# A change to a kernel

A Trainium2 kernel in raw Bass. Each change is traced through the code before it is run; then its result is given, and at the end why.

## The inputs

From the reference program:

~~~python
kernel_name = 'mk_flamingo_gated_d1_seqx_r8_9343a5'
~~~

The reference program's inputs, by name, type and shape:

~~~text
x: float32 [8, 128, 512]
ctx_4096: float32 [8, 128, 512]
mask_BxSxS2_ff1: float32 [8, 128, 128]
g_xattn: float32 [1]
g_ffn: float32 [1]
L0_xattn_wq: float32 [512, 4096]
L0_xattn_wk: float32 [512, 1024]
L0_xattn_wv: float32 [512, 1024]
L0_xattn_wo: float32 [4096, 512]
L0_ffn_W_gate: float32 [1376, 512]
L0_ffn_W_up: float32 [1376, 512]
L0_ffn_W_down: float32 [512, 1376]
~~~

## The kernel

This version passes the check below. Parts that the changes do not touch are left out, as marked.

~~~python
from contextlib import ExitStack
import concourse.bass as bass
from concourse import mybir
P = 128
F32 = mybir.dt.float32
F32R = mybir.dt.float32r
ALU = mybir.AluOpType
ACT = mybir.ActivationFunctionType
AX_X = mybir.AxisListType.X
LN_EPS = 1e-5
MASKED = -1e9
NO_BOUND = 3e38
WARM = 8
RING = 7
AHEAD = 5
BLK = 32
P_SLOTS = 4
WO_SLOTS = 6
AHEAD_GATE = 4
PAST = 5
def gated_cross_attention_block(
    nc: bass.Bass,
# ... lines 23 to 34 left out
):
    B, S, DM = x.shape
    KC = DM // P
    G = wk.shape[0]
    HPG = wo.shape[1]
    FC = w_ffn.shape[0]
    HALF = B // 2
    ROWS = HALF * S
    UNITS = G * B
    PAIRS = G // 2
# ... lines 45 to 49 left out
    def rope_units(g, b):
        if g + 1 == G:
            return []
        half, h = b // HALF, b % HALF
        units = [(g + 1, half, 0)] if h == 0 else []
        return units + [(g + 1, half, 1 + h)]
    def slot_of(n):
        return (n // B, n % B) if n < UNITS else None
    def units_in(u):
        at = slot_of(u + AHEAD - 3)
        return rope_units(*at) if at else []
    def later_weights(u):
        g, b = slot_of(u)
        return [("o", g, 2), ("o", g, 3)] if b == 0 and g >= 1 else []
    def first_weights(u):
        g, b = slot_of(u)
        out = []
        at = slot_of(u + AHEAD - 3)
        if at:
            gr, br = at
            if br == 0 and gr + 1 < G:
                out += [("q", gr + 1, 3)]
            if br >= 5 and gr + 2 < G:
                out += ([("k", gr + 2, 0)] if br == 5 else []) + [("q", gr + 2, br - 5)]
        if b in (1, 2) and g % 2 == 0 and g // 2 + 1 < PAIRS:
            out += [("v", g // 2 + 1, b - 1)]
        if b in (5, 7) and g + 1 < G:
            out += [("o", g + 1, (b - 5) // 2)]
        if 1 <= b <= 3 and g == G - 1:
            out += [[("first", 0, 0), ("first", 1, 0), ("down", 0, 0)][b - 1]]
        return out
    def slot_weights(u):
        return first_weights(u) + later_weights(u)
    bridge_weights = [("first", 2, 0), ("gate", 0, 0), ("up", 0, 0), ("first", 3, 0), ("first", 4, 0)]
    def step_weights(f):
        out = [("gate", f + 1, 0), ("up", f + 1, 0)] if f + 1 < FC else []
        out += [("first", f + AHEAD_GATE + 1, 0)] if f + AHEAD_GATE + 1 < FC else []
        return out + [("down", f + 1, 0)]
    def down_of(n):
        if n in (FC - 1, FC):
            return (1, 0) if n == FC - 1 else (0, FC - 1)
        return n // FC, n % FC
# ... lines 92 to 104 left out
    with ExitStack() as ctx:
        def sb(name, shape, dt=F32):
            return ctx.enter_context(nc.sbuf_tensor(name, shape, dt))
        def sem(name):
            return ctx.enter_context(nc.semaphore(name))
        xn_hi = sb("xn_hi", [P, 2, KC, ROWS], F32R)
        xn_lo = sb("xn_lo", [P, 2, KC, ROWS], F32R)
# ... lines 112 to 131 left out
        bound = sb("bound", [P, B, S])
# ... lines 133 to 135 left out
        swap = sb("swap", [P, 2, ROWS])
# ... lines 137 to 155 left out
        p_scratch = nc.dram_tensor("p_scratch", (P_SLOTS, P, HPG * P), F32, kind="Internal").ap()
        bank = [ctx.enter_context(nc.psum_tensor(f"bank{n}", [P, 512], F32)) for n in range(8)]
# ... lines 158 to 167 left out
        HB = 2 * P
        flat_hi = c_hi[:, :, :, :].rearrange("p a k r -> p (a k r)")
        flat_lo = c_lo[:, :, :, :].rearrange("p a k r -> p (a k r)")
        SIDE = 2 * DM
        SIDE_COLS = DM // 2 + 2 * DM
        STORE = SIDE + 2 * SIDE_COLS
        t23_hi = wq_hi[:, :, :].rearrange("p (t k) r -> p t k r", t=2)
        t23_lo = wq_lo[:, :, :].rearrange("p (t k) r -> p t k r", t=2)
        t4_hi, t4_lo = wo_hi[:, 2:4, :], wo_lo[:, 2:4, :]
# ... lines 177 to 180 left out
        def hidden_store(v, o, k, t, flat):
            rows = v[:, :, :].rearrange("p (n b) r -> p n (b r)", n=4)
            return ([rows[:, n, :] for n in range(4)] + [o[:, n, :] for n in (0, 1, 4, 5)]
                    + [k[:, :], t[:, :], flat[:, STORE:STORE + DM]])
        late_hi = hidden_store(v_hi, wo_hi, wk_hi, pt_hi, flat_hi)
        late_lo = hidden_store(v_lo, wo_lo, wk_lo, pt_lo, flat_lo)
        x_half = q_rot[:, 1, :, :]
        x_late = q_rot[:, 0, 2:4, :]
        t_sums = bound[:, :, :].rearrange("p b s -> p (b s)")
        s_sums = k_rot[:, :, :].rearrange("p a r -> p (a r)")
        p_first = [prob[:, n, :, :].rearrange("p h k -> p (h k)") for n in range(2)]
        p_first += [pt_raw[:, 0, :], pt_raw[:, 1, :], turned[:, :]]
# ... lines 193 to 219 left out
        xl_done, x_raw_ok, xh_hi_ok, xh_lo_ok = (
            sem(n) for n in ("xl_done", "x_raw_ok", "xh_hi_ok", "xh_lo_ok"))
        t_ok, xt_hi_ok, xt_lo_ok, t_hi_ok, t_lo_ok = (
            sem(n) for n in ("t_ok", "xt_hi_ok", "xt_lo_ok", "t_hi_ok", "t_lo_ok"))
        s_ok = sem("s_ok")
        p1_done, p2_done, p3_done, p4_done, p5_done, p6_done, p7_done = (sem(f"p{n}_done") for n in range(1, 8))
# ... lines 226 to 232 left out
        C_DVE = (0, 2, 5)
        C_POOL = tuple(b for b in range(B) if b not in C_DVE)
        def f32(ap):
            return ap.bitcast(F32)
        def part(t, b):
            return t[:, b // HALF, :, (b % HALF) * P:(b % HALF + 1) * P]
        def c_raw(b):
            return q_rot[:, b // HALF, b % HALF, :]
        def chunks(ap):
            return ap.rearrange("p (k r) -> p k r", k=KC)
        def heads(ap):
            return ap.rearrange("p (h r) -> p h r", h=HPG)
        def by_quarter(ap):
            return ap.rearrange("p (h i q) -> p i h q", h=HPG, q=BLK)
        def quarters(ap):
            return ap.rearrange("p (i h q) -> p i h q", h=HPG, q=BLK)
        def over_heads(ap):
            return ap.unsqueeze(1).broadcast_to([P, HPG, P])
        def rotated(unit):
            g, half, j = unit
            return k_rot[:, half, :] if j == 0 else q_rot[:, half, j - 1, :]
        def v_cols(g):
            return slice((g % 2) * P, (g % 2 + 1) * P)
        def weight(blk, hi):
            kind, n, m = blk
            if kind == "q":
                return (wq_hi if hi else wq_lo)[:, m, :]
            if kind == "k":
                return (wk_hi if hi else wk_lo)[:, :]
            if kind == "v":
                return (wv_hi if hi else wv_lo)[:, 2 * m:2 * m + 2, :].rearrange("p k r -> p (k r)")
            if kind == "o":
                return (wo_hi if hi else wo_lo)[:, (n * HPG + m) % WO_SLOTS, :]
            if kind == "down":
                return (wd_hi if hi else wd_lo)[:, n % 2 * DM:(n % 2 + 1) * DM]
            at = {"first": n % 2 * DM, "up": SIDE + n % 2 * SIDE_COLS, "gate": SIDE + n % 2 * SIDE_COLS + HB}[kind]
            return (flat_hi if hi else flat_lo)[:, at:at + {"first": DM, "up": HB, "gate": 2 * DM}[kind]]
        def sum_at(f, n):
            at = SIDE + f % 2 * SIDE_COLS + n * HB
            return slice(at, at + HB)
        def weight_split(blk):
            if blk in dve_blocks:
                return w_lo_dve_ok, dve_blocks.index(blk) + 1
            return w_lo_ok, pool_blocks.index(blk) + 1
        block = ctx.enter_context(nc.Block())
        @block.sync
        def _(sp):
            def load_c(b):
                sp.dma_start(c_raw(b), ctx_t[b].rearrange("p k r -> p (k r)")).then_inc(c_in[b], 16)
            def load_x(b):
                sp.dma_start(acc[:, b, :], x[b]).then_inc(x_in[b], 16)
# ... lines 284 to 300 left out
            def put_probs(u):
                n = u % P_SLOTS
                sp.wait_ge(turned_ok, u + 1)
                if u >= P_SLOTS:
                    sp.wait_ge(p_in[n], 16 * 4 * (u // P_SLOTS))
                sp.dma_start(p_scratch[n], turned[:, :]).then_inc(p_out[n], 16)
            def fetch_probs(u):
                n = u % P_SLOTS
                sp.wait_ge(p_out[n], 16 * (u // P_SLOTS + 1))
                if u >= 2:
                    sp.wait_ge(pt_lo_ok, u - 1)
                placed = p_scratch[n].rearrange("(i a) (k y) -> k a i y", a=BLK, k=4)
                for k in range(4):
                    to = pt_raw[k * BLK:(k + 1) * BLK, u % 2, :].rearrange("a (i y) -> a i y", i=4)
                    sp.dma_start(to, placed[k]).then_inc(p_in[n], 16)
            def store(b):
                sp.wait_ge(y_ok, b + 1)
                sp.dma_start(out[b], acc[:, b, :]).then_inc(out_stored, 16)
# ... lines 319 to 332 left out
            for b in range(HALF, B):
                load_x(b)
            sp.dma_start(bound[:, :, :], mask).then_inc(mask_in, 16)
            sp.dma_start(gate_in[:, :], gates).then_inc(gates_in, 16)
            for h in range(HPG):
# ... lines 338 to 375 left out
        def _(pe):
            def product(out_ps, lhs, rhs, first=True, last=True):
                (lh, ll), (rh, rl) = lhs, rhs
                pe.matmul(out_ps, lh, rh, start=first, stop=False)
                pe.matmul(out_ps, lh, rl, start=False, stop=False)
                return pe.matmul(out_ps, ll, rh, start=False, stop=last)
            def weights_ready(blk):
                pe.wait_ge(*weight_split(blk))
            def context_ready(b):
                if b in C_DVE:
                    pe.wait_ge(c_lo_dve_ok, C_DVE.index(b) + 1)
                else:
                    pe.wait_ge(c_lo_ok, C_POOL.index(b) + 1)
            def keep_clock(products):
                for _ in range(products):
                    pe.matmul(bank[3][:, 0:P], idn[:, :], idn[:, :], start=True, stop=True)
            def transpose_x(b, rows, ps):
                for k in range(KC):
                    mm = pe.transpose(ps[:, k * P:(k + 1) * P], rows[:, b % 2, k * P:(k + 1) * P], idn[:, :])
                return mm
            def first_transpose_x(b):
                pe.wait_ge(ln_rows, b + 1)
                if b >= 2:
                    pe.wait_ge(xn_lo_ok, b - 1)
                transpose_x(b, rows_first, ps_x_first[b % 2]).then_inc(xt_done, 1)
            def last_transpose_x(b):
                pe.wait_ge(ln_rows, B + b + 1)
                if 2 <= b < HALF:
                    pe.wait_ge(x_raw_ok, b - 1)
                elif b in (HALF, HALF + 1):
                    pe.wait_ge(exp_ok, UNITS - HALF - 1 + b)
                elif b >= HALF + 2:
                    pe.wait_ge(x_raw_ok, b - HALF + 1)
                transpose_x(b, rows_last, ps_x_last[b]).then_inc(xl_done, 1)
# ... lines 410 to 451 left out
            def weigh_values(u):
                g, b = u // B, u % B
                pe.wait_ge(pt_lo_ok, u + 1)
                pe.wait_ge(v_lo_ok, g // 2 * B + b + 1)
                if u >= 1:
                    pe.wait_ge(ot_lo_ok, u)
                product(ps_o[:, :], (v_hi[:, b, v_cols(g)], v_lo[:, b, v_cols(g)]),
                        (pt_hi[:, :], pt_lo[:, :])).then_inc(o_done, 1)
            def project_out(u):
                pe.wait_ge(ot_lo_ok, u + 1)
                if u >= 1:
                    pe.wait_ge(acc_ok, u)
                for h in range(HPG):
                    w = ("o", u // B, h)
                    weights_ready(w)
                    c = slice(h * P, (h + 1) * P)
                    product(ps_wo[:, :], (ot_hi[:, u % 2, c], ot_lo[:, u % 2, c]), (weight(w, True), weight(w, False)),
                            h == 0, h == HPG - 1).then_inc(wo_done, 1)
            def block_product(ps, a_cols, b_of):
                for k in range(2):
                    c = slice(a_cols.start + k * P, a_cols.start + (k + 1) * P)
                    mm = product(ps[:, :], (flat_hi[:, c], flat_lo[:, c]),
                                 (b_of[0][:, k, :], b_of[1][:, k, :]), k == 0, k == 1)
                return mm
# ... lines 476 to 482 left out
            def p1(f):
                weights_ready(("first", f, 0))
                if f == 0:
                    pe.wait_ge(xh_lo_ok, HALF)
                if f >= 2:
                    pe.wait_ge(c11_ok, f - 1 if f < AHEAD_GATE else f)
                at = f % 2 * DM
                block_product(ps_1[f], slice(at, at + HB), b11).then_inc(p1_done, 1)
            def p2(f):
                pe.wait_ge(p1_ok, f + 1)
                at = f % 2 * DM + HB
                block_product(ps_1[f], slice(at, at + HB), b21).then_inc(p2_done, 1)
            def p6(f):
                weights_ready(("up", f, 0))
                if f == 0:
                    pe.wait_ge(t_lo_ok, 2 * HALF)
                else:
                    pe.wait_ge(c21_ok, f)
                block_product(ps_64, sum_at(f, 2), t2).then_inc(p6_done, 1)
            def p5(f):
                if f == 0:
                    pe.wait_ge(xt_lo_ok, HALF)
                else:
                    pe.wait_ge(c12_ok, f)
                block_product(ps_53, sum_at(f, 1), t1).then_inc(p5_done, 1)
            def p7(f):
                if f == 0:
                    pe.wait_ge(c11_ok, AHEAD_GATE)
                else:
                    pe.wait_ge(u3_ok, f)
                block_product(ps_7, sum_at(f, 3), t3).then_inc(p7_done, 1)
            def p4(f):
                pe.wait_ge(u2_ok, f + 1)
                block_product(ps_64, sum_at(f, 0), t4).then_inc(p4_done, 1)
            def p3(f):
                pe.wait_ge(c22_ok, f + 1)
                block_product(ps_53, sum_at(f, 4), b22).then_inc(p3_done, 1)
            def down(n):
                half, f = down_of(n)
                if half == 0:
# ... lines 523 to 577 left out
            for u in range(UNITS):
# ... lines 579 to 586 left out
                for unit in units_in(u):
                    project_rope(unit)
                if g == G - 1 and 3 <= b <= 6:
                    last_transpose_x(b - 3)
                if g == G - 1 and b == 7:
                    p1(0)
            project_out(UNITS - 1)
            p1(1)
            p2(0)
            last_transpose_x(4)
            p2(1)
            last_transpose_x(5)
            p1(2)
            last_transpose_x(6)
            p2(2)
            last_transpose_x(7)
            p1(3)
            p2(3)
            for f in range(FC):
                p6(f)
# ... lines 607 to 619 left out
        def _(act):
            def split_c(b):
                act.wait_ge(c_in[b], 16)
                act.activation(part(c_hi, b), chunks(c_raw(b)), ACT.Copy).then_inc(c_hi_ok, 1)
            def split_w(blk):
                n = block_no[blk]
                kind, i, m = blk
                act.wait_ge(w_in[n % RING], 16 * (n // RING + 1))
                if kind == "v" and i >= 1:
                    act.wait_ge(v_done, i * B)
                elif kind == "k" and i >= 1:
                    act.wait_ge(rope_done, rope_no[(i - 1, 1, 0)] + 1)
                elif kind == "q" and i >= 1:
                    act.wait_ge(rope_done, rope_no[(i - 1, 1, 1 + m)] + 1)
                elif kind == "o" and i * HPG + m >= WO_SLOTS:
                    before = i * HPG + m - WO_SLOTS
                    act.wait_ge(wo_done, (before // HPG * B + B - 1) * HPG + before % HPG + 1)
                elif kind in ("first", "up", "gate") and i < 2:
                    act.wait_ge(rope_done, rope_no[(G - 1, 1, 0)] + 1)
                elif kind == "first":
                    act.wait_ge(p2_done, i - 1)
                elif kind == "up":
                    act.wait_ge(p4_done, i - 1)
                elif kind == "gate":
                    act.wait_ge(p3_done, i - 1)
                elif kind == "down" and i < 2:
                    act.wait_ge(v_done, PAIRS * B)
                elif kind == "down" and i - 2 == FC:
                    act.wait_ge(y_done, HALF)
                elif kind == "down":
                    act.wait_ge(dn_done, i - 1 if i - 2 < FC else i - 2)
                src = raw[:, n % RING, :]
                if kind == "up":
                    src = src[:, HB:DM]
                elif kind == "gate":
                    act.wait_ge(s_ok, 4 * (i + 1))
                    src = s_sums
                act.activation(weight(blk, True), src, ACT.Copy).then_inc(w_hi_ok, 1)
            def take_xn(b, total, ps):
                act.wait_ge(xt_done, total + 1)
                act.activation(part(xn_hi, b), chunks(ps[:, :]), ACT.Copy).then_inc(xn_hi_ok, 1)
            def first_row(b):
                act.wait_ge(ln_shift, b // HALF + 1)
                if b >= 2:
                    act.wait_ge(xt_done, b - 1)
                act.activation(rows_first[:, b % 2, :], acc[:, b, :], ACT.Identity,
                               bias=shift[:, b:b + 1], scale=rstd[:, b:b + 1]).then_inc(ln_rows, 1)
            def last_row(b):
                act.wait_ge(ln_shift, 2 + b + 1)
                if b >= 2:
                    act.wait_ge(xl_done, b - 1)
                act.activation(rows_last[:, b % 2, :], acc[:, b, :], ACT.Identity,
                               bias=shift[:, b:b + 1], scale=rstd[:, b:b + 1]).then_inc(ln_rows, 1)
            def first_xn(b):
                take_xn(b, b, ps_x_first[b % 2])
            def take_x_half(b):
                act.wait_ge(xl_done, b + 1)
                act.activation(x_half[:, b, :], ps_x_last[b][:, :], ACT.Copy).then_inc(x_raw_ok, 1)
                act.wait_ge(x_raw_ok, b + 1)
                act.activation(part(xn_hi, b), chunks(x_half[:, b, :]), ACT.Copy).then_inc(xh_hi_ok, 1)
            def take_x_late(n):
                act.wait_ge(xl_done, HALF + n + 1)
                if n >= 2:
                    act.wait_ge(xt_lo_ok, n - 1)
                act.activation(x_late[:, n % 2, :], ps_x_last[HALF + n][:, :], ACT.Copy).then_inc(x_raw_ok, 1)
            def t_high(n):
                c = slice(n * P, (n + 1) * P)
                act.wait_ge(t_ok, 4 * n + 2)
                act.activation(part(xn_hi, HALF + n), chunks(x_late[:, n % 2, :]), ACT.Copy).then_inc(xt_hi_ok, 1)
                act.wait_ge(t_ok, 4 * n + 4)
                act.activation(t23_hi[:, :, :, c], t_sums[:, 0:DM].rearrange("p (t k r) -> p t k r", t=2, k=2),
                               ACT.Copy).then_inc(t_hi_ok, 1)
                act.activation(t4_hi[:, :, c], t_sums[:, DM:DM + HB].rearrange("p (k r) -> p k r", k=2),
                               ACT.Copy).then_inc(t_hi_ok, 1)
            def swap_halves(unit):
                n = rope_no[unit]
                ps = ps_rope[n % 2]
                act.wait_ge(rope_done, n + 1)
                if n >= 2:
                    act.wait_ge(sin_ok, n - 1)
                act.activation(swap[0:P // 2, n % 2, :], ps[P // 2:P, :], ACT.Copy)
                act.activation(swap[P // 2:P, n % 2, :], ps[0:P // 2, :], ACT.Copy).then_inc(swap_ok, 1)
            def take_v(pair, b):
                n = pair * B + b
                ps = ps_v_first[b % 4] if pair == 0 else ps_v
                act.wait_ge(v_done, n + 1)
                act.activation(v_hi[:, b, :], ps[:, 0:2 * P], ACT.Copy).then_inc(v_hi_ok, 1)
            def exponentials(u):
                act.wait_ge(s_max_ok, u + 1)
                if u >= 2:
                    act.wait_ge(turned_ok, u - 1)
                for h in range(HPG):
                    e = act.activation(prob[:, u % 2, h, :], ps_s[u % 2][:, h * P:(h + 1) * P], ACT.Exp,
                                       bias=nmax[:, u % 4, h:h + 1], scale=-1.0, accum_out=rsum[:, u % 4, h:h + 1])
                e.then_inc(exp_ok, 1)
            def normalise(u):
                act.wait_ge(rinv_ok, u + 1)
                for h in range(HPG):
                    p1 = prob[:, u % 2, h, :]
                    e = act.activation(p1, p1, ACT.Copy, scale=rinv[:, u % 4, h:h + 1])
                e.then_inc(prob_ok, 1)
            def take_probs(u):
                act.wait_ge(p_in[u % P_SLOTS], 16 * 4 * (u // P_SLOTS + 1))
                if u >= 1:
                    act.wait_ge(o_done, u)
                act.activation(pt_hi[:, :], pt_raw[:, u % 2, :], ACT.Copy).then_inc(pt_hi_ok, 1)
            def take_outputs(u):
                act.wait_ge(o_done, u + 1)
                act.activation(by_quarter(ot_hi[:, u % 2, :]), quarters(ps_o[:, :]), ACT.Copy).then_inc(ot_hi_ok, 1)
# ... lines 729 to 766 left out
            act.wait_ge(bound_cmp, 1)
            act.activation(bound[:, :, :], bound[:, :, :], ACT.Copy, scale=-NO_BOUND, bias=-MASKED).then_inc(bound_ok, 1)
            swap_halves((0, 0, 2))
            first_xn(4)
# ... lines 771 to 802 left out
            for u in range(UNITS):
                g, b = slot_of(u)
                take_outputs(u)
                if u + 1 < UNITS:
                    take_probs(u + 1)
                for blk in first_weights(u):
                    split_w(blk)
                if u + AHEAD - 1 < UNITS:
                    exponentials(u + AHEAD - 1)
                for blk in later_weights(u):
                    split_w(blk)
                if u + AHEAD - 1 < UNITS - HALF:
                    normalise(u + AHEAD - 1)
                if g % 2 == 1 and g // 2 + 1 < PAIRS:
                    take_v(g // 2 + 1, b)
                if g == G - 1 and 2 <= b <= 5:
                    last_row(b - 2)
                for unit in units_in(u):
                    swap_halves(unit)
                if g == G - 1 and 3 <= b <= 6:
                    take_x_half(b - 3)
            def take_p1(f):
                act.wait_ge(p1_done, f + 1)
                if f >= PAST:
                    act.wait_ge(c11_ok, f - PAST + 1)
                    act.wait_ge(u2_ok, f - PAST + 1)
                act.activation(p_first[f % PAST], ps_1[f][:, :], ACT.Copy).then_inc(p1_ok, 1)
            def early_silu(f):
                act.wait_ge(c11_ok, f + 1)
                act.activation(silu_early[f % PAST], silu_early[f % PAST], ACT.Silu).then_inc(silu_early_ok, 1)
            def late_silu(f):
                act.wait_ge(c12_ok, f + 1)
                if f >= 1:
                    act.wait_ge(hid_late_ok, f)
                act.activation(silu_late, c12, ACT.Silu).then_inc(silu_late_ok, 1)
            def early_high(f):
                act.wait_ge(hid_early_ok, f + 1)
                if f >= 2:
                    act.wait_ge(dn_done, f - 1)
                act.activation(hid_hi[f % 2], hid_early, ACT.Copy).then_inc(hid_hi_ok, 1)
            def late_high(f):
                act.wait_ge(hid_late_ok, f + 1)
                act.activation(late_hi[f], hid_late, ACT.Copy).then_inc(late_hi_ok, 1)
            take_p1(0)
            last_row(4)
            last_row(5)
            take_p1(1)
            early_silu(0)
            split_w(("first", 2, 0))
            take_x_late(0)
            split_w(("gate", 0, 0))
            split_w(("up", 0, 0))
            early_silu(1)
            split_w(("first", 3, 0))
            last_row(6)
            take_x_late(1)
            t_high(0)
            take_p1(2)
            last_row(7)
            take_x_late(2)
            t_high(1)
            early_silu(2)
            split_w(("first", 4, 0))
            take_x_late(3)
            t_high(2)
            take_p1(3)
            t_high(3)
            early_silu(3)
            for f in range(FC):
                if f >= 1:
# ... lines 873 to 891 left out
        def _(dve):
            def sub(out_lo, whole, hi):
                return dve.tensor_tensor(out_lo, whole, f32(hi), ALU.subtract)
            def split_c(b):
                dve.wait_ge(c_hi_ok, b + 1)
                sub(part(c_lo, b), chunks(c_raw(b)), part(c_hi, b)).then_inc(c_lo_dve_ok, 1)
            def split_w(blk):
                n = block_no[blk]
                dve.wait_ge(w_hi_ok, n + 1)
                sub(weight(blk, False), raw[:, n % RING, :], weight(blk, True)).then_inc(w_lo_dve_ok, 1)
            def ln_stat(b, total):
                if total < B:
                    dve.wait_ge(x_in[b], 16)
                else:
                    dve.wait_ge(acc_ok, UNITS - B + b + 1)
                dve.bn_stats(stats[:, b, :], acc[:, b, :]).then_inc(ln_stats, 1)
            def ln_moments(b, total):
                dve.wait_ge(ln_stats, total + 1)
                dve.bn_aggr(meanvar[:, b, :], stats[:, b, :]).then_inc(ln_aggr, 1)
            def ln_add_eps(b0, b1, aggregated):
                dve.wait_ge(ln_aggr, aggregated)
                dve.tensor_scalar(minus_mean[:, b0:b1], meanvar[:, b0:b1, 0], -1.0, None, ALU.mult)
                dve.tensor_scalar(vareps[:, b0:b1], meanvar[:, b0:b1, 1], LN_EPS, None, ALU.add).then_inc(ln_var, 1)
            def split_xn(b, total, ps):
                dve.wait_ge(xn_hi_ok, total + 1)
                sub(part(xn_lo, b), chunks(ps[:, :]), part(xn_hi, b)).then_inc(xn_lo_ok, 1)
            def first_xn(b):
                split_xn(b, b, ps_x_first[b % 2])
            def t_parts(n):
                late = x_late[:, n % 2, :]
                dve.wait_ge(x_raw_ok, HALF + n + 1)
                if n >= 1:
                    dve.wait_ge(t_lo_ok, 2 * n)
                dve.tensor_tensor(t_sums[:, HB:DM], late[:, HB:DM], late[:, 0:HB], ALU.subtract).then_inc(t_ok, 1)
                dve.wait_ge(t_ok, 4 * n + 1)
                dve.tensor_tensor(late[:, 0:HB], late[:, 0:HB], x_half[:, n, 0:HB], ALU.subtract).then_inc(t_ok, 1)
                dve.wait_ge(t_ok, 4 * n + 2)
                dve.tensor_tensor(t_sums[:, 0:HB], late[:, HB:DM], late[:, 0:HB], ALU.subtract).then_inc(t_ok, 1)
                dve.wait_ge(t_ok, 4 * n + 3)
                dve.tensor_tensor(t_sums[:, DM:DM + HB], x_half[:, n, HB:DM], t_sums[:, 0:HB],
                                  ALU.subtract).then_inc(t_ok, 1)
            def t_low(n):
                c = slice(n * P, (n + 1) * P)
                dve.wait_ge(t_hi_ok, 2 * n + 1)
                sub(t23_lo[:, :, :, c], t_sums[:, 0:DM].rearrange("p (t k r) -> p t k r", t=2, k=2),
                    t23_hi[:, :, :, c]).then_inc(t_lo_ok, 1)
                dve.wait_ge(t_hi_ok, 2 * n + 2)
                sub(t4_lo[:, :, c], t_sums[:, DM:DM + HB].rearrange("p (k r) -> p k r", k=2),
                    t4_hi[:, :, c]).then_inc(t_lo_ok, 1)
            def weight_sums(f):
                up, gate = block_no[("up", f, 0)], block_no[("gate", f, 0)]
                dve.wait_ge(w_in[up % RING], 16 * (up // RING + 1))
                dve.wait_ge(w_in[gate % RING], 16 * (gate // RING + 1))
                if f >= 1:
                    dve.wait_ge(*weight_split(("gate", f - 1, 0)))
                u, g = raw[:, up % RING, :], raw[:, gate % RING, :]
                s1, s2, s3, s4 = (s_sums[:, n * HB:(n + 1) * HB] for n in range(4))
                dve.tensor_tensor(s1, u[:, 0:HB], u[:, HB:DM], ALU.add).then_inc(s_ok, 1)
                dve.tensor_tensor(s3, g[:, 0:HB], u[:, 0:HB], ALU.subtract).then_inc(s_ok, 1)
                dve.wait_ge(s_ok, 4 * f + 1)
                dve.tensor_tensor(s2, s1, g[:, 0:HB], ALU.subtract).then_inc(s_ok, 1)
                dve.wait_ge(s_ok, 4 * f + 3)
                dve.tensor_tensor(s4, g[:, HB:DM], s2, ALU.subtract).then_inc(s_ok, 1)
            def rope_cos(unit):
                n = rope_no[unit]
                dve.wait_ge(swap_ok, n + 1)
                if n >= 2:
                    dve.wait_ge(rot_ok, n - 1)
                dve.tensor_tensor(heads(rope_c[:, n % 2, :]), heads(ps_rope[n % 2][:, :]),
                                  over_heads(cos_k if unit[2] == 0 else cos_q), ALU.mult).then_inc(cos_ok, 1)
            def rope_sin(unit):
                n = rope_no[unit]
                dve.tensor_tensor(heads(rope_s[:, n % 2, :]), heads(swap[:, n % 2, :]),
                                  over_heads(sin_k if unit[2] == 0 else sin_q), ALU.mult).then_inc(sin_ok, 1)
            def rotate(unit):
                rope_cos(unit)
                rope_sin(unit)
            def split_v(pair, b):
                n = pair * B + b
                ps = ps_v_first[b % 4] if pair == 0 else ps_v
                dve.wait_ge(v_hi_ok, n + 1)
                sub(v_lo[:, b, :], ps[:, 0:2 * P], v_hi[:, b, :]).then_inc(v_lo_ok, 1)
            def row_max(u):
                ps = ps_s[u % 2]
                dve.wait_ge(s_done, u + 1)
                dve.tensor_tensor(heads(ps[:, :]), heads(ps[:, :]), over_heads(bound[:, u % B, :]),
                                  ALU.max).then_inc(s_bound_ok, 1)
                dve.wait_ge(s_bound_ok, u + 1)
                dve.tensor_reduce(nmax[:, u % 4, :], heads(ps[:, :]), AX_X, ALU.min).then_inc(s_max_ok, 1)
            def invert_sums(u):
                dve.wait_ge(exp_ok, u + 1)
                dve.reciprocal(rinv[:, u % 4, :], rsum[:, u % 4, :]).then_inc(rinv_ok, 1)
            def turn_probs(u):
                dve.wait_ge(prob_ok, u + 1)
                if u >= 1:
                    dve.wait_ge(p_out[(u - 1) % P_SLOTS], 16 * ((u - 1) // P_SLOTS + 1))
                dve.transpose(turned[:, :].rearrange("p (k h q) -> p h k q", h=HPG, q=BLK),
                              prob[:, u % 2, :, :].rearrange("p h (k q) -> p h k q", q=BLK)).then_inc(turned_ok, 1)
            def split_outputs(u):
                dve.wait_ge(ot_hi_ok, u + 1)
                sub(by_quarter(ot_lo[:, u % 2, :]), quarters(ps_o[:, :]), by_quarter(ot_hi[:, u % 2, :])).then_inc(ot_lo_ok, 1)
            def add_out(u):
                dve.wait_ge(wo_done, HPG * (u + 1))
                b = u % B
                dve.scalar_tensor_tensor(out=acc[:, b, :], in0=ps_wo[:, :], scalar=gate_tanh[:, 0:1],
                                         in1=acc[:, b, :], op0=ALU.mult, op1=ALU.add).then_inc(acc_ok, 1)
# ... lines 998 to 1030 left out
            dve.wait_ge(mask_in, 16)
            dve.tensor_scalar(bound[:, :, :], bound[:, :, :], 0.0, None, ALU.not_equal).then_inc(bound_cmp, 1)
            rotate((0, 1, 0))
            rotate((0, 0, 1))
# ... lines 1035 to 1066 left out
            for u in range(UNITS):
# ... lines 1068 to 1077 left out
                if u + AHEAD < UNITS:
                    row_max(u + AHEAD)
                if g == G - 1 and b >= 1:
                    ln_moments(b - 1, B + b - 1)
                if g % 2 == 1 and g // 2 + 1 < PAIRS:
                    split_v(g // 2 + 1, b)
                for unit in units_in(u):
                    rotate(unit)
            def early_gate(f):
                dve.wait_ge(p2_done, f + 1)
                if f >= PAST:
                    dve.wait_ge(hid_early_ok, f - PAST + 1)
                dve.tensor_tensor(silu_early[f % PAST], ps_1[f][:, :], p_first[f % PAST], ALU.add).then_inc(c11_ok, 1)
            def second_u(f):
                dve.wait_ge(p6_done, f + 1)
                if f >= 1:
                    dve.wait_ge(u3_ok, f)
                dve.tensor_tensor(u2, ps_64[:, :], p_first[f % PAST], ALU.add).then_inc(u2_ok, 1)
            def fourth_u(f):
                dve.wait_ge(u2_ok, f + 1)
                dve.wait_ge(p5_done, f + 1)
                if f >= 1:
                    dve.wait_ge(c12_ok, f)
                dve.tensor_tensor(u4, ps_53[:, :], u2, ALU.add).then_inc(u4_ok, 1)
            def third_u(f):
                dve.wait_ge(p7_done, f + 1)
                if f >= 1:
                    dve.wait_ge(c21_ok, f)
                dve.tensor_tensor(u3, ps_7[:, :], u2, ALU.add).then_inc(u3_ok, 1)
            def late_up(f):
                dve.wait_ge(u3_ok, f + 1)
                if f >= 2:
                    dve.wait_ge(hid_late_ok, f - 1)
                dve.tensor_tensor(c22[f % 2], ps_53[:, :], u3, ALU.add).then_inc(c22_ok, 1)
# ... lines 1112 to 1121 left out
            def early_low(f):
                dve.wait_ge(hid_hi_ok, f + 1)
                sub(hid_lo[f % 2], hid_early, hid_hi[f % 2]).then_inc(hid_lo_ok, 1)
            def late_gate(f):
                dve.wait_ge(p3_done, f + 1)
                dve.wait_ge(u4_ok, f + 1)
                if f >= 1:
                    dve.wait_ge(silu_late_ok, f)
                dve.tensor_tensor(c12, ps_53[:, :], u4, ALU.add).then_inc(c12_ok, 1)
            def late_hidden(f):
                dve.wait_ge(silu_late_ok, f + 1)
                dve.wait_ge(c22_ok, f + 1)
                if f >= 1:
                    dve.wait_ge(late_lo_ok, f)
                dve.tensor_tensor(hid_late, silu_late, c22[f % 2], ALU.mult).then_inc(hid_late_ok, 1)
            def late_low(f):
                dve.wait_ge(late_hi_ok, f + 1)
                sub(late_lo[f], hid_late, late_hi[f]).then_inc(late_lo_ok, 1)
            def add_y(b):
                dve.wait_ge(y_done, b + 1)
                dve.scalar_tensor_tensor(out=acc[:, b, :], in0=ps_y[b // HALF][b % HALF][:, :], scalar=gate_tanh[:, 1:2],
                                         in1=acc[:, b, :], op0=ALU.mult, op1=ALU.add).then_inc(y_ok, 1)
            add_out(UNITS - 1)
            ln_stat(B - 1, 2 * B - 1)
            ln_moments(B - 1, 2 * B - 1)
            early_gate(0)
            weight_sums(0)
            t_parts(0)
            early_gate(1)
            t_low(0)
            t_parts(1)
            t_low(1)
            t_parts(2)
            early_gate(2)
            t_low(2)
            t_parts(3)
            t_low(3)
            early_gate(3)
            for f in range(FC):
# ... lines 1161 to 1180 left out
        def _(pool):
            def sub(out_lo, whole, hi):
                return pool.tensor_tensor(out_lo, whole, f32(hi), ALU.subtract)
            def split_c(b):
                pool.wait_ge(c_hi_ok, b + 1)
                sub(part(c_lo, b), chunks(c_raw(b)), part(c_hi, b)).then_inc(c_lo_ok, 1)
            def split_w(blk):
                n = block_no[blk]
                pool.wait_ge(w_hi_ok, n + 1)
                src = {"up": raw[:, n % RING, HB:DM], "gate": s_sums}.get(blk[0], raw[:, n % RING, :])
                sub(weight(blk, False), src, weight(blk, True)).then_inc(w_lo_ok, 1)
            def ln_scale(b0, b1, count):
                pool.wait_ge(ln_var, count)
                pool.tensor_tensor(rstd[:, b0:b1], vareps[:, b0:b1], minus_half[:, b0:b1],
                                   ALU.pow).then_inc(ln_rstd, 1)
                pool.wait_ge(ln_rstd, count)
                pool.tensor_tensor(shift[:, b0:b1], minus_mean[:, b0:b1], rstd[:, b0:b1],
                                   ALU.mult).then_inc(ln_shift, 1)
            def ln_last(b):
                pool.wait_ge(ln_aggr, B + b + 1)
                pool.tensor_scalar(minus_mean[:, b:b + 1], meanvar[:, b:b + 1, 0], -1.0, None, ALU.mult)
                pool.tensor_scalar(vareps[:, b:b + 1], meanvar[:, b:b + 1, 1], LN_EPS, None, ALU.add).then_inc(ln_var, 1)
                ln_scale(b, b + 1, 2 + b + 1)
            def rotate(unit):
                n = rope_no[unit]
                pool.wait_ge(cos_ok, n + 1)
                pool.wait_ge(sin_ok, n + 1)
                pool.tensor_tensor(rotated(unit), rope_c[:, n % 2, :], rope_s[:, n % 2, :], ALU.add).then_inc(rot_ok, 1)
            def normalise(u):
                pool.wait_ge(rinv_ok, u + 1)
                p4 = prob[:, u % 2, :, :]
                pool.tensor_tensor(p4, p4, rinv[:, u % 4, :].unsqueeze(2).broadcast_to([P, HPG, P]),
                                   ALU.mult).then_inc(prob_ok, 1)
            def x_half_low(b):
                pool.wait_ge(xh_hi_ok, b + 1)
                sub(part(xn_lo, b), chunks(x_half[:, b, :]), part(xn_hi, b)).then_inc(xh_lo_ok, 1)
            def xt_low(n):
                pool.wait_ge(xt_hi_ok, n + 1)
                sub(part(xn_lo, HALF + n), chunks(x_late[:, n % 2, :]), part(xn_hi, HALF + n)).then_inc(xt_lo_ok, 1)
            def split_probs(u):
                pool.wait_ge(pt_hi_ok, u + 1)
                sub(pt_lo[:, :], pt_raw[:, u % 2, :], pt_hi[:, :]).then_inc(pt_lo_ok, 1)
            pool.memset(minus_half[:, :], -0.5).then_inc(half_ok, 1)
            pool.wait_ge(half_ok, 1)
            split_c(1)
            split_c(3)
# ... lines 1227 to 1252 left out
            for u in range(UNITS):
                g, b = slot_of(u)
                if u + 1 < UNITS:
                    split_probs(u + 1)
                if UNITS - HALF <= u + AHEAD - 1 < UNITS:
                    normalise(u + AHEAD - 1)
                for blk in slot_weights(u):
                    split_w(blk)
                if g == G - 1 and b >= 1:
                    ln_last(b - 1)
                for unit in units_in(u):
                    rotate(unit)
                if g == G - 1 and 3 <= b <= 6:
                    x_half_low(b - 3)
            ln_last(B - 1)
            split_w(("first", 2, 0))
            split_w(("gate", 0, 0))
            split_w(("up", 0, 0))
            split_w(("first", 3, 0))
            xt_low(0)
            xt_low(1)
            split_w(("first", 4, 0))
            xt_low(2)
            xt_low(3)
# ... lines 1277 to 1281 left out
def rope_tables(n_rows, dim, np):
    inv_freq = 1.0 / np.float32(10000.0) ** (np.arange(0, dim, 2, dtype=np.float32) / np.float32(dim))
    ang = np.arange(n_rows, dtype=np.float32)[:, None] * inv_freq[None, :].astype(np.float32)
    cos, sin = np.cos(ang), np.sin(ang)
    cos = np.concatenate([cos, cos], axis=1)
    sin = np.concatenate([-sin, sin], axis=1)
    by = -1.0 / np.sqrt(np.float64(dim))
    return np.stack([cos.T * by, sin.T * by, cos.T, sin.T]).astype(np.float32)
def kernel(x, ctx_4096, mask_BxSxS2_ff1, g_xattn, g_ffn, L0_xattn_wq, L0_xattn_wk, L0_xattn_wv, L0_xattn_wo,
# ... lines 1291 to 1297 left out
    B, S, DM = x.shape
    KC, G = DM // P, wk.shape[1] // P
    HPG = wq.shape[1] // (G * P)
    F = w_gate.shape[0]
    FC = -(-F // P)
    pad = FC * P - F
    def kcols(w, heads):
        return w.reshape(KC, P, G, heads, P).transpose(2, 3, 1, 0, 4).reshape(G, heads, P, KC * P)
    def chunked(w):
        return np.pad(w, ((0, pad), (0, 0))).reshape(FC, P, KC, P).transpose(0, 3, 2, 1).reshape(FC, P, KC * P)
    wv_pairs = wv.reshape(2, KC // 2, P, G // 2, 2 * P).transpose(3, 0, 2, 1, 4).reshape(G // 2, 2, P, KC * P)
    down = np.pad(w_down.T, ((0, pad), (0, 0))).reshape(FC, P, DM)
# ... lines 1310 to 1326 left out
    ins = [nc.dram_tensor(n, a.shape, mybir.dt.from_np(a.dtype), kind="ExternalInput").ap() for n, a in arrays.items()]
    out = nc.dram_tensor("out_0", (B, S, DM), F32, kind="ExternalOutput").ap()
# ... lines 1329 to 1332 left out
~~~

## The check

Each version is built for the chip and then run in the instruction-level simulator with its race detector on. The run must end, and the outputs must be finite and agree with the reference within bounds. A version can fail by a data race, a semaphore race, a deadlock, NaN or inf, wrong values, a read of memory that it has not written, or a refusal by the build. The simulator fills memory that was never written with NaN and refuses most reads of bytes that still belong to an earlier tile.

## Change 1, to the kernel above

~~~diff
--- before.py
+++ after.py
@@ -75,12 +75,13 @@
             out += [("v", g // 2 + 1, b - 1)]
         if b in (5, 7) and g + 1 < G:
             out += [("o", g + 1, (b - 5) // 2)]
-        if 1 <= b <= 3 and g == G - 1:
-            out += [[("first", 0, 0), ("first", 1, 0), ("down", 0, 0)][b - 1]]
+        if g == G - 1:
+            out += {1: [("first", 0, 0)], 2: [("first", 1, 0)], 4: [("first", 2, 0)], 5: [("first", 3, 0)],
+                    6: [("gate", 0, 0), ("up", 0, 0)], 7: [("down", 0, 0)]}.get(b, [])
         return out
     def slot_weights(u):
         return first_weights(u) + later_weights(u)
-    bridge_weights = [("first", 2, 0), ("gate", 0, 0), ("up", 0, 0), ("first", 3, 0), ("first", 4, 0)]
+    bridge_weights = [("first", 4, 0)]
     def step_weights(f):
         out = [("gate", f + 1, 0), ("up", f + 1, 0)] if f + 1 < FC else []
         out += [("first", f + AHEAD_GATE + 1, 0)] if f + AHEAD_GATE + 1 < FC else []
@@ -253,6 +254,8 @@
             return k_rot[:, half, :] if j == 0 else q_rot[:, half, j - 1, :]
         def v_cols(g):
             return slice((g % 2) * P, (g % 2 + 1) * P)
+        def first_at(f):
+            return SIDE + SIDE_COLS + (f - 2) * DM if f in (2, 3) else f % 2 * DM
         def weight(blk, hi):
             kind, n, m = blk
             if kind == "q":
@@ -265,7 +268,7 @@
                 return (wo_hi if hi else wo_lo)[:, (n * HPG + m) % WO_SLOTS, :]
             if kind == "down":
                 return (wd_hi if hi else wd_lo)[:, n % 2 * DM:(n % 2 + 1) * DM]
-            at = {"first": n % 2 * DM, "up": SIDE + n % 2 * SIDE_COLS, "gate": SIDE + n % 2 * SIDE_COLS + HB}[kind]
+            at = {"first": first_at(n), "up": SIDE + n % 2 * SIDE_COLS, "gate": SIDE + n % 2 * SIDE_COLS + HB}[kind]
             return (flat_hi if hi else flat_lo)[:, at:at + {"first": DM, "up": HB, "gate": 2 * DM}[kind]]
         def sum_at(f, n):
             at = SIDE + f % 2 * SIDE_COLS + n * HB
@@ -486,11 +489,11 @@
                     pe.wait_ge(xh_lo_ok, HALF)
                 if f >= 2:
                     pe.wait_ge(c11_ok, f - 1 if f < AHEAD_GATE else f)
-                at = f % 2 * DM
+                at = first_at(f)
                 block_product(ps_1[f], slice(at, at + HB), b11).then_inc(p1_done, 1)
             def p2(f):
                 pe.wait_ge(p1_ok, f + 1)
-                at = f % 2 * DM + HB
+                at = first_at(f) + HB
                 block_product(ps_1[f], slice(at, at + HB), b21).then_inc(p2_done, 1)
             def p6(f):
                 weights_ready(("up", f, 0))
@@ -590,16 +593,16 @@
                     last_transpose_x(b - 3)
                 if g == G - 1 and b == 7:
                     p1(0)
+                    last_transpose_x(4)
             project_out(UNITS - 1)
+            last_transpose_x(5)
+            p2(0)
             p1(1)
-            p2(0)
-            last_transpose_x(4)
+            last_transpose_x(6)
+            p1(2)
             p2(1)
-            last_transpose_x(5)
-            p1(2)
-            last_transpose_x(6)
+            last_transpose_x(7)
             p2(2)
-            last_transpose_x(7)
             p1(3)
             p2(3)
             for f in range(FC):
@@ -634,10 +637,12 @@
                 elif kind == "o" and i * HPG + m >= WO_SLOTS:
                     before = i * HPG + m - WO_SLOTS
                     act.wait_ge(wo_done, (before // HPG * B + B - 1) * HPG + before % HPG + 1)
-                elif kind in ("first", "up", "gate") and i < 2:
+                elif kind == "first" and i < AHEAD_GATE or kind in ("up", "gate") and i == 0:
                     act.wait_ge(rope_done, rope_no[(G - 1, 1, 0)] + 1)
+                elif kind in ("up", "gate") and i == 1:
+                    act.wait_ge(p2_done, AHEAD_GATE)
                 elif kind == "first":
-                    act.wait_ge(p2_done, i - 1)
+                    act.wait_ge(p2_done, i - 3 if i < AHEAD_GATE + 2 else i - 1)
                 elif kind == "up":
                     act.wait_ge(p4_done, i - 1)
                 elif kind == "gate":
@@ -805,8 +810,9 @@
                 take_outputs(u)
                 if u + 1 < UNITS:
                     take_probs(u + 1)
-                for blk in first_weights(u):
-                    split_w(blk)
+                if g < G - 1:
+                    for blk in first_weights(u):
+                        split_w(blk)
                 if u + AHEAD - 1 < UNITS:
                     exponentials(u + AHEAD - 1)
                 for blk in later_weights(u):
@@ -815,12 +821,18 @@
                     normalise(u + AHEAD - 1)
                 if g % 2 == 1 and g // 2 + 1 < PAIRS:
                     take_v(g // 2 + 1, b)
-                if g == G - 1 and 2 <= b <= 5:
-                    last_row(b - 2)
                 for unit in units_in(u):
                     swap_halves(unit)
-                if g == G - 1 and 3 <= b <= 6:
-                    take_x_half(b - 3)
+                if g == G - 1:
+                    if b >= 4:
+                        take_x_half(b - 4)
+                    if 2 <= b <= 5:
+                        last_row(b - 2)
+                    if b == 7:
+                        last_row(4)
+                        last_row(5)
+                    for blk in first_weights(u):
+                        split_w(blk)
             def take_p1(f):
                 act.wait_ge(p1_done, f + 1)
                 if f >= PAST:
@@ -844,27 +856,21 @@
                 act.wait_ge(hid_late_ok, f + 1)
                 act.activation(late_hi[f], hid_late, ACT.Copy).then_inc(late_hi_ok, 1)
             take_p1(0)
-            last_row(4)
-            last_row(5)
-            take_p1(1)
-            early_silu(0)
-            split_w(("first", 2, 0))
             take_x_late(0)
-            split_w(("gate", 0, 0))
-            split_w(("up", 0, 0))
-            early_silu(1)
-            split_w(("first", 3, 0))
             last_row(6)
             take_x_late(1)
             t_high(0)
-            take_p1(2)
             last_row(7)
+            take_p1(1)
+            early_silu(0)
+            split_w(("first", 4, 0))
             take_x_late(2)
             t_high(1)
+            take_p1(2)
+            take_x_late(3)
+            early_silu(1)
+            t_high(2)
             early_silu(2)
-            split_w(("first", 4, 0))
-            take_x_late(3)
-            t_high(2)
             take_p1(3)
             t_high(3)
             early_silu(3)
@@ -938,6 +944,9 @@
                 dve.wait_ge(t_hi_ok, 2 * n + 2)
                 sub(t4_lo[:, :, c], t_sums[:, DM:DM + HB].rearrange("p (k r) -> p k r", k=2),
                     t4_hi[:, :, c]).then_inc(t_lo_ok, 1)
+            def x_half_low(b):
+                dve.wait_ge(xh_hi_ok, b + 1)
+                sub(part(xn_lo, b), chunks(x_half[:, b, :]), part(xn_hi, b)).then_inc(xh_lo_ok, 1)
             def weight_sums(f):
                 up, gate = block_no[("up", f, 0)], block_no[("gate", f, 0)]
                 dve.wait_ge(w_in[up % RING], 16 * (up // RING + 1))
@@ -1079,6 +1088,10 @@
                     row_max(u + AHEAD)
                 if g == G - 1 and b >= 1:
                     ln_moments(b - 1, B + b - 1)
+                if g == G - 1 and b >= 4:
+                    x_half_low(b - 4)
+                if g == G - 1 and b == 5:
+                    weight_sums(0)
                 if g % 2 == 1 and g // 2 + 1 < PAIRS:
                     split_v(g // 2 + 1, b)
                 for unit in units_in(u):
@@ -1141,20 +1154,19 @@
                 dve.wait_ge(y_done, b + 1)
                 dve.scalar_tensor_tensor(out=acc[:, b, :], in0=ps_y[b // HALF][b % HALF][:, :], scalar=gate_tanh[:, 1:2],
                                          in1=acc[:, b, :], op0=ALU.mult, op1=ALU.add).then_inc(y_ok, 1)
+            t_parts(0)
             add_out(UNITS - 1)
             ln_stat(B - 1, 2 * B - 1)
             ln_moments(B - 1, 2 * B - 1)
+            t_parts(1)
             early_gate(0)
-            weight_sums(0)
-            t_parts(0)
+            t_low(0)
+            t_parts(2)
+            t_low(1)
             early_gate(1)
-            t_low(0)
-            t_parts(1)
-            t_low(1)
-            t_parts(2)
+            t_parts(3)
+            t_low(2)
             early_gate(2)
-            t_low(2)
-            t_parts(3)
             t_low(3)
             early_gate(3)
             for f in range(FC):
@@ -1211,9 +1223,6 @@
                 p4 = prob[:, u % 2, :, :]
                 pool.tensor_tensor(p4, p4, rinv[:, u % 4, :].unsqueeze(2).broadcast_to([P, HPG, P]),
                                    ALU.mult).then_inc(prob_ok, 1)
-            def x_half_low(b):
-                pool.wait_ge(xh_hi_ok, b + 1)
-                sub(part(xn_lo, b), chunks(x_half[:, b, :]), part(xn_hi, b)).then_inc(xh_lo_ok, 1)
             def xt_low(n):
                 pool.wait_ge(xt_hi_ok, n + 1)
                 sub(part(xn_lo, HALF + n), chunks(x_late[:, n % 2, :]), part(xn_hi, HALF + n)).then_inc(xt_lo_ok, 1)
@@ -1256,19 +1265,13 @@
                     split_probs(u + 1)
                 if UNITS - HALF <= u + AHEAD - 1 < UNITS:
                     normalise(u + AHEAD - 1)
+                if g == G - 1 and b >= 1:
+                    ln_last(b - 1)
                 for blk in slot_weights(u):
                     split_w(blk)
-                if g == G - 1 and b >= 1:
-                    ln_last(b - 1)
                 for unit in units_in(u):
                     rotate(unit)
-                if g == G - 1 and 3 <= b <= 6:
-                    x_half_low(b - 3)
             ln_last(B - 1)
-            split_w(("first", 2, 0))
-            split_w(("gate", 0, 0))
-            split_w(("up", 0, 0))
-            split_w(("first", 3, 0))
             xt_low(0)
             xt_low(1)
             split_w(("first", 4, 0))
~~~

### Trace

1. Hunks in order.
 - `first_weights`: last-group blocks now come at b=1,2,4,5,6,6,7. `bridge_weights` is cut to first 4.
 - `first_at`, `weight`: first 2 and 3 move inside flat_hi/flat_lo.
 - PE `p1`, `p2` offsets follow. The PE tail puts lt(4) (`last_transpose_x(4)`) in slot b=7 and reorders p1/p2/lt.
 - ACT `split_w`: waits on rope_done and p2_done change.
 - ACT last-group slots: take_x_half at b>=4, last_row(4) and (5) at b=7, weights last. The ACT tail is reordered.
 - DVE: gains `x_half_low` (xn_lo, xh_lo_ok) and weight_sums(0) at b=5 (s_sums, s_ok). Its tail interleaves t_parts, t_low and early_gate anew.
 - Pool: loses x_half_low and four tail splits, and ln_last moves before the weights.

2. Columns of the flat buffers. With KC=4, DM=512 and HB=256: SIDE=1024, SIDE_COLS=1280, STORE=3584. `first_at(2)` = 2304..2816 and `first_at(3)` = 2816..3328. Up 1 and gate 1 occupy 2304..2560 and 2560..3584, so they overlap first 2 and 3. Does gate 1 overwrite first 3 too early? `act.wait_ge(p2_done, AHEAD_GATE)` asks for 4, so p2(3) is complete. First 4 lies at 0 and waits p2_done 1, after first 0's last reader. First 5 waits 2 and sits where first 1 was. First 6 waits 5, so p2(4) is done. The layout holds, and late_hi's slice at 3584 stays clear.

3. Context bytes under first 2 and 3 at b=4 and 5. `rope_done, rope_no[(G - 1, 1, 0)] + 1` covers the last K projection. The passing code guarded up and gate 1 over the same columns with that value. project_v is left out, but its last pair is consumed in group G-3, where take_v stands, which is before that K projection is issued in G-2.

4. Block order. ACT issues first 0, first 1, first 2, first 3, gate 0, up 0, down 0, then first 4, and Pool splits in the same order. Gate still precedes up, so w_lo_ok for up implies gate's split and thus the sums. load_w is left out, so its ring waits cannot be checked.

5. weight_sums(0) at DVE b=5 writes `s_sums`, which is k_rot. Could scores(63) still read k_rot? DVE ran `row_max(u + AHEAD)` at b=2, which waits `s_done` 64, so the last scores are complete. ACT's gate split at b=6 waits s_ok 4, produced in DVE slot 5. No cycle shows here.

6. Half transposes. lt(0) at PE b=3 needs last_row(0), issued at ACT b=2. lt(2) at b=5 needs x_raw_ok 1 from take_x_half(0) at ACT b=4, and last_row(2) at b=4. lt(3) at b=6 needs x_raw_ok 2 from ACT b=5. take_x_half(3) at ACT b=7 needs xl_done 4 from PE b=6. DVE x_half_low(3) at b=7 then brings xh_lo_ok to 4, which p1(0) awaits. lt(4) needs ln_rows B+5, from last_row(4) at ACT b=7, whose ln_shift 7 comes from Pool ln_last(4) at b=5. Each producer stands before its consumer, and none of them needs p1(0).

7. Pool's swap of ln_last and split_w: ln_last(b-1) needs ln_aggr B+b from DVE slot b. The weights behind it at b=1..7 are read only by the feed-forward part, so nothing feeding ln_aggr waits on them.

8. Start of the DVE tail: `t_parts(0)`. It waits `x_raw_ok` 5. ACT runs take_p1(0), then take_x_late(0), which waits xl_done 5 from lt(4) at the end of PE slot 7. p1(0) needed only DVE's slot-7 work. n=0 skips the t_lo_ok wait. t_ok goes from 0 to 4. Then add_out(UNITS-1) waits wo_done from project_out(UNITS-1), whose ot_lo_ok does not depend on t_parts. This part runs.

9. Next on DVE is `t_parts(1)`, then `early_gate(0)`, then `t_low(0)`. Inside t_parts, ahead of its first instruction, stand the unchanged lines
 `if n >= 1:`
 `dve.wait_ge(t_lo_ok, 2 * n)`
 so for n=1 the wait is for t_lo_ok >= 2. Who raises t_lo_ok? Only the two `.then_inc(t_lo_ok, 1)` in `t_low`, on DVE itself, two per call. Before this point the new tail has called t_low zero times. In the old order t_low(0) stood ahead of t_parts(1). The count is 0 and DVE stops.

10. Could a hidden line supply the two increments? The remaining printed user of the semaphore is PE's `pe.wait_ge(t_lo_ok, 2 * HALF)` = 8, exactly the sum of four t_low calls. t_low writes from t_sums, which t_parts(0) first fills in the tail, so an earlier call in the hidden loop lines would have nothing to split, and would push the total past 8. Does any other engine unblock DVE? ACT t_high(0) waits t_ok 2 and 4, both met, and raises t_hi_ok to 2, but that only enables t_low(0), which sits behind the blocked wait in DVE's in-order queue.

11. Spread of the stop. early_gate(0) never runs, so c11_ok stays 0. ACT early_silu(0) waits c11_ok 1 for ever and PE p1(2) waits c11_ok 1 for ever. Nothing stores y. The same fault recurs at t_parts(2), which needs 4 while only t_low(0) precedes it, and at t_parts(3), which needs 6 with two t_low calls ahead.

12. The guard is not idle: t_parts(1) writes `t_sums[:, HB:DM]`, which t_low(0) and t_high(0) read. It simply cannot be satisfied in this order.

13. Remaining places. take_x_late(2) follows t_high(0), which waited t_ok 4, so DVE has finished with x_late slot 0, and xt_lo_ok 1 covers Pool. take_x_late(3) follows t_high(1) in the same way. take_p1(0) overwrites prob slot 0 after p1(0), which follows weigh_values(63), reached through p_out and turned_ok. The PSUM names ps_1 and ps_x_last are bound in omitted lines, so bank sharing under the new PE order cannot be settled.

14. Weighing. The self-wait on DVE is certain on every schedule: t_parts(1) needs t_lo_ok 2 and its sole producer is queued behind it. No printed line gives an earlier race, and a bank overlap could only be possible, not shown. The forecast is a deadlock with DVE held at t_parts(1).

Verdict before the run: it deadlocks (chance of passing: 2 in 100).

### Result

The version deadlocked.

~~~text
DeadlockException: Deadlock detected!
simulate(): machine quiescent with 49 timeline(s) still parked — deadlock:
  core 0 I-4532: parked on SemWait { wait: SyncWait { sync_type: semaphore, id: 198, ant_name: Some("c11_ok"), wait_mode: sem_ge_imm, wait_value: Some(1), wait_reg: None }, receive_overhead_ns: 29 }
  core 0 I-7130: parked on SemWait { wait: SyncWait { sync_type: semaphore, id: 198, ant_name: Some("c11_ok"), wait_mode: sem_ge_imm, wait_value: Some(1), wait_reg: None }, receive_overhead_ns: 8 }
  core 0 I-824: parked on SemWait { wait: SyncWait { sync_type: semaphore, id: 129, ant_name: Some("w_lo_ok"), wait_mode: sem_ge_imm, wait_value: Some(81), wait_reg: None }, receive_overhead_ns: 0 }
  core 0 I-8793: parked on SemWait { wait: SyncWait { sync_type: semaphore, id: 185, ant_name: Some
~~~

## Trying a fix

Step 9 found this fault, and step 11 its repeats. The two printed waits for c11_ok 1 fit ACT's early_silu(0) and PE's p1(2), both behind DVE's t_parts(1). The w_lo_ok 81 wait is likely downstream in a left-out part; the message is cut at its fourth entry.

~~~diff
--- before.py
+++ after.py
@@ -1159,12 +1159,12 @@
             ln_stat(B - 1, 2 * B - 1)
             ln_moments(B - 1, 2 * B - 1)
+            t_low(0)
             t_parts(1)
             early_gate(0)
-            t_low(0)
+            t_low(1)
             t_parts(2)
-            t_low(1)
             early_gate(1)
+            t_low(2)
             t_parts(3)
-            t_low(2)
             early_gate(2)
             t_low(3)
~~~

Each t_parts(n) now follows t_low(n-1), so its waits for 2, 4 and 6 are met. ACT's t_high(0) needs nothing behind t_low(0); t_high(2) stands behind early_silu(1) and t_high(3) behind early_silu(2), whose gates precede t_low(2) and t_low(3). PE's p2 calls and transposes also find their producers first. What stays open is a race over a PSUM bank or a ring slot bound in left-out lines, or a fault in the feed-forward loop that the stop hid. Chance of passing: 84 in 100.

The patched version passed the check.

The run confirms that putting `t_low(n - 1)` ahead of `t_parts(n)` ends the deadlock, and it shows no second fault in the simulator; the patched version was not run on a chip. This is a cure. It gives up one part of the change: `t_parts(n + 1)` ahead of `t_low(n)`. A second buffer for `t_sums` could keep that. That the `w_lo_ok` wait lies downstream was a guess at left-out lines, and the pass agrees with it.

## Why change 1 failed

A wait whose sole producer is later on the same in-order queue can never be met. That rule comes from the code and from the Trainium skill's page on PSUM, which calls the VectorE queue strict FIFO. The earlier kernel had the same guard, met because `t_low(0)` preceded `t_parts(1)`, and likewise for each later pair. A chip would hang too (not run).

The trace in hindsight. Step 9 decided it, and the run of the patched version bears it out: only the order of these DVE calls was changed, and the kernel ran to its end. Step 10 closed the way out through other engines.

The recounts of step 11 hold: `t_parts(2)` would need 4 with 2 available, and `t_parts(3)` would need 6 with 4.

Step 10's exclusion of hidden `t_low` calls was an inference, and both results agree with it. Step 13's claim that `p1(0)` follows `weigh_values(63)` rests on left-out loop lines, and step 4's open ring waits rest on the left-out `load_w`. The pass shows no fault from those ring waits, nor from the bank sharing that step 13 left open, but it does not show how the banks are bound.

To carry over. When calls on one in-order queue are reordered to work a stage ahead, recount each wait whose only producer is on that same queue. If the wait guards a single buffer, either keep its producer ahead of it, or, to run the next producer before the previous consumer, add a second buffer and lower the threshold to match.
